# A change to a kernel

A Trainium2 kernel in raw Bass for eight cores. Each change is traced through the code before it is run; then its result is given, and at the end why.

## The inputs

From the reference program:

~~~python
kernel_name = 'mk_conv_preact_d2_conv_nhwc192_r2_f5de6b'
~~~

The reference program's inputs, by name, type and shape, before any split over the cores:

~~~text
x: float32 [16, 32, 32, 96]
L0_conv_Wq: float32 [96, 8, 32]
L0_conv_bq: float32 [8, 32]
L0_conv_Wk: float32 [98, 8, 32]
L0_conv_bk: float32 [8, 32]
L0_conv_Wv: float32 [98, 8, 32]
L0_conv_bv: float32 [8, 32]
L0_conv_Wo: float32 [8, 32, 96]
L0_conv_bo: float32 [96]
L1_conv_A: float32 [96, 96]
L1_conv_Bv: float32 [96]
L1_conv_Cv: float32 [96]
L1_conv_Dv: float32 [96]
L1_conv_res_scale: float32 [1]
~~~

## The kernel

This version passes the check below. Parts that the changes do not touch are left out, as marked.

~~~python
import concourse.bass as bass
from concourse import mybir
from contextlib import ExitStack
def after(eng, semaphore, count):
    if count > 0:
        eng.wait_ge(semaphore, count)
def scan_pieces(chunks, length, groups, ends_first):
    pieces, place, last = [], {}, length - 1
    def piece(name, powers, c0, c1, j, shift, src_j, *needs):
        place[name] = len(pieces)
        pieces.append((powers, c0, c1, j, shift, src_j, max([place[n] + 1 for n in needs], default=0)))
    def inside(c):
        return f"inside{next(n for n, (c0, c1) in enumerate(groups) if c0 <= c < c1)}.{last}"
    def end(c, powers):
        before = inside(0) if c == 1 else f"end{c - 1}"
# ... lines 16 to 33 left out
def conv_attention_scan(nc, ins, out, shape, heads, depth, groups):
    B, H, W, C = shape
    f32 = mybir.dt.float32
    ALU, ACT, AX = mybir.AluOpType, mybir.ActivationFunctionType, mybir.AxisListType
    P = 128
    N_TOK = H * W
    HP, WP = H + 2, W + 2
    BR, BC = 4, 8
    KR, KC = BR + 2, BC + 2
    NB, NQ, NK, KPAD = W // BC, BR * BC, KR * KC, 64
    STRIPS = H // BR
    SLOTS = B * STRIPS
    HG = heads // 2
    QC = NB * NQ
    CA = C + 3
    NSEQ = H + W + 2
    CHUNK = 4
# ... lines 51 to 53 left out
    NJ = N_TOK // P
    K_ROWS = [[(0, 6), (6, 8), (14, 10), (24, 10)], [(0, 10), (10, 12), (22, 12)]]
    VALUE_BUFS = 3
    V_ROWS, V_PAIRS = [(0, 12), (12, 24), (24, HP)], NB // 2
    V_KEYS = KC * max(r1 - r0 for r0, r1 in V_ROWS)
    WIN_SLOTS = [-1, 0, 3, 7, 8, 10]
    V_SLOTS = [0, 1, 1, 2, 4, 5, 7, 8, 9, 10, 11, 12]
# ... lines 61 to 64 left out
    y_v = out.rearrange("b h w c -> b (h w c)").rearrange("b (p n) -> b p n", p=P)
    PLACES = ("early", "mid", "late", "end")
    JOBS = {(-1, n): job for n, job in enumerate([("XT", 0, 0), ("XT", 0, 1), ("G1", 0), ("K", 0, 0, 0), ("K", 0, 0, 1)])}
    JOBS |= {(0, "early"): ("K", 0, 1, 0), (0, "mid"): ("K", 0, 1, 1), (1, "mid"): ("K", 0, 2, 0), (2, "early"): ("K", 0, 2, 1),
             (2, "end"): ("XT", 1, 0), (3, "early"): ("XT", 1, 1), (3, "late"): ("K", 0, 3, 0), (4, "early"): ("K", 0, 3, 1),
             (5, "mid"): ("G1", 1), (7, "early"): ("K", 1, 0, 0), (7, "mid"): ("K", 1, 0, 1),
# ... lines 71 to 95 stand in the diff
        wo = sb("wo", [P, 2, C])
        rows_in = sb("rows_in", [2, heads * depth + W + H])
        wv_rows, pos = rows_in[:, 0:heads * depth], rows_in[:, heads * depth:]
        wv_pos = sb("wv_pos", [P, 2, 2])
        drift = sb("drift", [2, C])
        lines = sb("lines", [C, W + H])
# ... lines 102 to 105 left out
        POWER = {1: A1, 2: A2, 3: A3, 4: A4}
        vecs = sb("vecs", [C, 5])
        bvec, cvec, dvec, res_vec, bovec = (vecs[:, n:n + 1] for n in range(5))
        drvec, minus_b = made_vecs[:, 0:1], made_vecs[:, 1:2]
        by_token = sb("by_token", [P, 2, NJ * C])
# ... lines 111 to 117 stand in the diff
        q_sb = sb("q_sb", [P, 2, 2, QC])
        DS = depth + 1
        v_tok = sb("v_tok", [P, 2, NB, 2, HG, DS])
        v_sb = sb("v_sb", [P, VALUE_BUFS, NB, 2, HG, DS])
        mx = sb("mx", [P, 2, heads])
        rsum = sb("rsum", [P, 2, heads])
        probs = sb("probs", [P, 2, heads, KPAD])
        pt_sb = sb("pt_sb", [P, 2, HG, NB, NQ])
# ... lines 126 to 128 left out
        STATS2 = 4
        stats2 = sb("stats2", [C, 2, STATS2, 6])
        gn2 = sb("gn2", [C, 2, 4])
# ... lines 132 to 138 left out
        gain = sb("gain", [C, 2, 2])
        direct = sb("direct", [C, 2, 2, H])
        weighed_lines = sb("weighed_lines", [C, 2, H])
# ... lines 142 to 151 stand in the diff
        def count(s, g):
            return s + 1 + (g or 0)
        def heads_of(g):
# ... lines 155 to 172 stand in the diff
        turned, ot_ready = sem("turned"), sem("ot_ready")
        projected, x1_ready, q_done, q_ready = (sem(n) for n in ("projected", "x1_ready", "q_done", "q_ready"))
        v_done, v_ready = sem("v_done"), sem("v_ready")
        win_ready = sem("win_ready")
        v_loaded = [sem(f"v_loaded{n}") for n in range(VALUE_BUFS)]
        xp_ready, res_ready, scale2 = (sem(n) for n in ("xp_ready", "res_ready", "scale2"))
        stats1_done, guarded1, rstd1 = (sem(n) for n in ("stats1_done", "guarded1", "rstd1"))
        stats2_done, averaged2, guarded2, rstd2 = (sem(n) for n in ("stats2_done", "averaged2", "guarded2", "rstd2"))
        members_made = sem("members_made")
        g2_done = sem("g2_done")
# ... lines 183 to 195 left out
        y_ready = [sem("y_ready0"), sem("y_ready1")]
        y_pool = sem("y_pool")
        out_done = [sem("out_done0"), sem("out_done1")]
# ... lines 199 to 213 stand in the diff
        def key_part(i, part, keys):
            r0, n = K_ROWS[i][part]
            return keys.rearrange("p (r w) -> p r w", w=WP)[:, r0:r0 + n, :]
        def key_bank(i, part, bank):
            n = K_ROWS[i][part][1]
            return bank[:, 0:n * WP].rearrange("p (r w) -> p r w", w=WP)
        def value_parts(s):
            i, n = divmod(s, STRIPS)
            parts = [(len(V_ROWS) * i + g, max(r0, BR * n), min(r1, BR * n + KR)) for g, (r0, r1) in enumerate(V_ROWS)]
            return [p for p in parts if p[1] < p[2]]
        def loads_of(s):
            return 16 * sum(2 * len(value_parts(n)) for n in range(s % VALUE_BUFS, s + 1, VALUE_BUFS))
        def groups_at(slot):
# ... lines 227 to 238 stand in the diff
            return state[:, i].rearrange("c a j n -> c (a j) n")[:, t0:t1, W:W + H]
        def diagonal(i, k):
            return state[:, i].rearrange("c a j n -> c (a j) n")[:, :, W + H + k]
        POOL_CHUNKS = [[(0, 4), (4, 8)], [(0, 2), (2, 4), (4, 6)]]
        DVE_CHUNKS = (6, 8)
        POOL_ROWS = H // 2
# ... lines 245 to 278 left out
        def _(sp):
            sp.dma_start(ident, ins["constants"][:, 0:P]).then_inc(norm_in, 16)
            half = slice(NJ // 2 * C, NJ * C)
# ... lines 282 to 289 stand in the diff
            sp.dma_start(by_token[:, 1, :], x_v[1]).then_inc(x_loaded, 16)
            sp.dma_start(xp[C:CA, 1, :], ins["pos_k"]).then_inc(pos_in[1], 16)
            def load_values(s):
                after(sp, pv_done, s - VALUE_BUFS + 1)
                for g, r0, r1 in value_parts(s):
                    sp.wait_ge(v_ready, V_PAIRS * (g + 1))
                    n, first = divmod(s, STRIPS)[1], V_ROWS[g % len(V_ROWS)][0]
                    dst, src = KC * (r0 - BR * n), KC * (r0 - first)
                    for e in range(2):
                        sp.dma_start(v_sb[KPAD * e + dst:KPAD * e + dst + KC * (r1 - r0), s % VALUE_BUFS, :, e].rearrange("k b j d -> k b (j d)"),
                                     v_tok[src:src + KC * (r1 - r0), g % 2, :, e].rearrange("k b j d -> k b (j d)")).then_inc(v_loaded[s % VALUE_BUFS], 16)
            sp.wait_ge(values_zeroed, 1)
            sp.wait_ge(ones_made, 1)
            for s in range(SLOTS):
                load_values(s)
            for i in range(2):
                for u in range(2):
                    sp.wait_ge(out_copied[i], u + 1)
                    half = slice(NJ // 2 * C * u, NJ // 2 * C * (u + 1))
                    sp.dma_start(y_v[i][:, half], by_token[:, i, half]).then_inc(stored, 16)
            sp.wait_ge(stored, 16 * 4)
        @block.tensor
        def _(pe):
            def scores(s):
# ... lines 314 to 344 stand in the diff
                g, pair = divmod(m, V_PAIRS)
                i, part = divmod(g, len(V_ROWS))
                r0, r1 = V_ROWS[part]
                after(pe, v_ready, m)
                pe.wait_ge(win_ready, g + 1)
                for t in range(2):
                    dst = v_ps[0:KC * (r1 - r0), heads * depth * t:heads * depth * (t + 1)].rearrange("k (e j d) -> k e j d", e=2, d=depth)
                    done = nc.tensor.matmul(dst, xw[:, g % 2, 2 * pair + t, 0:KC * (r1 - r0)], wv.rearrange("c (j e d) -> c e j d", e=2, d=depth),
                                            start=True, stop=True)
                done.then_inc(v_done, 1)
            def transposes(s, g=None):
# ... lines 356 to 362 stand in the diff
                done.then_inc(transposed, 1)
            def weighted(s, g=None):
                pe.wait_ge(v_loaded[s % VALUE_BUFS], loads_of(s))
# ... lines 366 to 389 stand in the diff
                        pe.wait_ge(ot_ready, s + 1 + half)
                    done = nc.tensor.matmul(proj_bank(s), wo[:, half, :], ot_sb[:, s % 2, half, :],
                                            start=(half == 0), stop=(half == 1))
                done.then_inc(projected, 1)
            def group_statistics(bank, stats):
                stats = stats[:, :, :].rearrange("c k n -> c (k n)")
                n = stats.shape[1]
                for m in range(MEMBERS):
                    done = nc.tensor.matmul(bank[0:C, n * m:n * m + n], members[:, m, :], stats, start=True, stop=True)
                return done
            def run_job(job):
                bank = BANK_OF.get(job, job_ps)
                if job[0] == "XT":
                    i, u = job[1:]
                    for j in range(NJ // 2):
                        jj = u * (NJ // 2) + j
                        done = nc.tensor.transpose(bank[0:C, P * j:P * j + P], by_token[:, i, C * jj:C * jj + C], ident)
                elif job[0] == "K":
                    _, i, part, hg = job
                    done = nc.tensor.matmul(key_bank(i, part, bank), wk[:, P * hg:P * hg + P], key_part(i, part, xp[:, i, :]), start=True, stop=True)
                else:
                    done = group_statistics(bank, stats1 if job[0] == "G1" else stats2[:, job[1]])
                done.then_inc(job_done, 1)
            def job_slot(s, where):
                job = JOBS.get((s, where))
# ... lines 415 to 427 stand in the diff
                    pe.wait_ge(stats1_done, 2 * (i + 1))
                elif job[0] == "G2":
                    pe.wait_ge(stats2_done, STATS2 * (i + 1))
                elif job[0] == "K":
                    pe.wait_ge(xp_ready, 2 * i + 2)
                run_job(job)
            def power_round(r):
                if r:
                    pe.wait_ge(power_made, r)
                else:
                    pe.wait_ge(scan_in, SCAN_IN)
                for n, (_, left, right) in enumerate(ROUNDS[r]):
                    dst = scan_ps[0:C, C * n:C * n + C]
                    if left is None:
                        done = nc.tensor.transpose(dst, powers[:, right, :], ident[0:C, 0:C])
# ... lines 443 to 445 left out
            def scan_product(i, p):
# ... lines 447 to 458 left out
                for j, power in enumerate(terms):
                    done = nc.tensor.matmul(scan_bank(i, p)[:, :, j, :], powers[:, POWER[power], :], state[:, i, c0 - shift:c1 - shift, src_j, :],
                                            start=True, stop=True)
                done.then_inc(scan_mm[i], 1)
            def out_transposes(i, u):
                pe.wait_ge(y_ready[i], u + 1)
                after(pe, y_pool, i * u)
                for j in range(NJ // 2):
                    done = nc.tensor.transpose(OUT_BANKS[i][u][:, C * j:C * j + C], y_cm[:, i, u * (NJ // 2) + j, :], ident[0:C, 0:C])
                done.then_inc(out_done[i], 1)
            def keep_busy(n, bank):
                for _ in range(n):
                    nc.tensor.matmul(bank[:, 0:P], blank[:, :], blank[:, :], start=True, stop=True)
            pe.wait_ge(blank_zeroed, 1)
            keep_busy(7, pt_ps)
            pe.wait_ge(norm_in, 16)
            for u in range(2):
# ... lines 476 to 488 stand in the diff
            for g in range(2):
                done = nc.tensor.matmul(scan_ps[0:2, 0:C], wv_pos[:, g, :], wo[:, g, :], start=(g == 0), stop=(g == 1))
            done.then_inc(drift_done, 1)
            keep_busy(1, pt_ps)
            pe.wait_ge(weights_in, 16)
            pe.wait_ge(pos_in[0], 16)
            pe.wait_ge(borders_zeroed, 1)
            pe.wait_ge(xp_ready, 1)
            run_job(("K", 0, 0, 0))
# ... lines 498 to 504 stand in the diff
                scores(s)
                for k in pieces_at(s, 1):
                    scan_product(0, k)
# ... lines 508 to 512 left out
                    weighted(s - 2)
                for k in pieces_at(s, 2):
                    scan_product(0, k)
# ... lines 516 to 521 stand in the diff
                for m in pairs_at(s)[-1:]:
                    values(m)
                if 1 <= s < LAST:
                    transposes(s - 1)
                for k in pieces_at(s, 3):
                    scan_product(0, k)
# ... lines 528 to 535 stand in the diff
                    turn(s - 2)
                job_slot(s, "end")
                if POWER_SLOT <= s < POWER_SLOT + len(ROUNDS):
                    power_round(s - POWER_SLOT)
            weighted(LAST - 1)
# ... lines 541 to 546 left out
            turn(LAST, 0)
            scan_product(0, next(rest))
            turn(LAST, 1)
            project(LAST - 1)
# ... lines 551 to 559 stand in the diff
            for u in range(2):
                out_transposes(0, u)
            keep_busy(6, scan_ps)
# ... lines 563 to 565 left out
        def _(act):
            def windows(g):
                i, part = divmod(g, len(V_ROWS))
                r0, r1 = V_ROWS[part]
# ... lines 570 to 572 left out
                src = bass.AP(tensor=first.tensor, offset=first.offset, ap=[first.ap[0], [BC, NB], [WP, r1 - r0], [1, KC]])
                nc.scalar.activation(xw[:, g % 2, :, 0:KC * (r1 - r0)].rearrange("p b (r w) -> p b r w", w=KC), src, ACT.Copy).then_inc(win_ready, 1)
            def exps(s, g=None):
                act.wait_ge(shifted, count(s, g))
                pr = probs[:, s % 2, heads_of(g), 0:NK]
                nc.scalar.activation(pr, pr, ACT.Exp, scale=SCALE).then_inc(exped, 1)
# ... lines 579 to 585 stand in the diff
                readers = [s for s in range(SLOTS) if g - 2 in [part[0] for part in value_parts(s)]]
                for s in readers[-VALUE_BUFS:]:
                    act.wait_ge(v_loaded[s % VALUE_BUFS], loads_of(s))
                act.wait_ge(v_done, m + 1)
                nc.scalar.activation(v_tok[0:n, g % 2, 2 * pair:2 * pair + 2].rearrange("k b e j d -> k (b e j) d")[:, :, 0:depth],
                                     v_ps[0:n, :].rearrange("k (h d) -> k h d", d=depth), ACT.Copy)\
                    .then_inc(v_ready, 1)
            def pt_copy(s, g=None):
                after(act, pv_done, s - 1)
                act.wait_ge(transposed, count(s, g))
# ... lines 596 to 598 left out
            def ot_copy(s, g=None):
                after(act, projected, s - 1)
                act.wait_ge(turned, count(s, g))
                h0, h1 = (0, 2) if g is None else (g, g + 1)
                nc.scalar.activation(ot_sb[:, s % 2, h0:h1].rearrange("p g q -> p (g q)"), ot_bank(g)[:, QC * h0:QC * h1], ACT.Copy).then_inc(ot_ready, 1)
            def drain_job(job):
                bank = BANK_OF.get(job, job_ps)
                act.wait_ge(job_done, done_at(job))
                if job[0] == "XT":
# ... lines 608 to 630 stand in the diff
                tokens = x1[:, i, :].rearrange("c (h w) -> c w h", w=W)
                nc.scalar.activation(rows(i, t0, t1), tokens[:, t0:t1], ACT.Identity, bias=b_bv[:, i, :], scale=s_bv[:, i, :])\
                    .then_inc(in_act[i], 1)
            def own_part(i):
                act.wait_ge(gain_ready, i + 1)
                nc.scalar.activation(own[:, i, :], x1[:, i, :], ACT.Identity, bias=gain[:, i, 1:2], scale=gain[:, i, 0:1]).then_inc(own_ready[i], 1)
            def weigh_down(i, c0, c1):
                act.wait_ge(scan_add[i], pieces_through(PIECES[i], c1 - 1))
                after(act, down_pool[0], i * len(POOL_CHUNKS[0]))
                dst = weighed[:, 0, chunk_rows(c0, c1)].rearrange("c (h w) -> c h w", w=W)
                nc.scalar.activation(dst, down(i, c0, c1), ACT.Copy, scale=cvec).then_inc(down_weighed[i], 1)
            def weigh_along(i, c0, c1):
                act.wait_ge(scan_add[i], len(PIECES[i]) if c1 == CHUNKS else pieces_through(PIECES[i], c1 - 1))
                after(act, y_ready[0], 2 * i)
                dst = weighed[:, 1, :].rearrange("c (h w) -> c h w", w=W)[:, :, CHUNK * c0:CHUNK * c1]
                nc.scalar.activation(dst, along(i, c0, c1), ACT.Copy, scale=cvec).then_inc(along_weighed[i], 1)
            def out_copy(i, u):
                act.wait_ge(out_done[i], u + 1)
                n = NJ // 2 * C
# ... lines 650 to 682 stand in the diff
                if s >= 3:
                    ot_copy(s - 3)
                if s == SCAN_FROM:
                    scan_inputs(0, 0, HALF)
                    scan_inputs(0, HALF, H)
# ... lines 688 to 727 left out
                    out_copy(i, u)
        @block.vector
# ... lines 730 to 737 stand in the diff
                after(dve, shifted, s - 1)
                nc.vector.tensor_reduce(mx[:, s % 2, heads_of(g)], probs[:, s % 2, heads_of(g), 0:NK], AX.X, ALU.max).then_inc(maxed, 1)
            def normalize_heads(s, g=None):
                order = "p (h d) -> p h d"
                by_heads = o_bank(g)[:, 0:heads * DS].rearrange(order, d=DS)[:, heads_of(g)]
                dve.wait_ge(pv_done, count(s, g))
                nc.vector.reciprocal(rsum[:, s % 2, heads_of(g)].unsqueeze(2), by_heads[:, :, depth:DS]).then_inc(recipd, 1)
                after(dve, turned, s - 1)
                dve.wait_ge(recipd, count(s, g))
                o_heads = by_heads[:, :, 0:depth]
                nc.vector.tensor_tensor(o_sb[:, s % 2, :].rearrange(order, d=depth)[:, heads_of(g)], o_heads,
                                        rsum[:, s % 2, heads_of(g)].unsqueeze(2).broadcast_to(list(o_heads.shape)), ALU.mult).then_inc(o_ready, 1)
# ... lines 750 to 759 left out
            def moments2(i, k):
                n = N_TOK // STATS2
                dve.wait_ge(x1_ready, STRIPS * i + (k + 1) * STRIPS // STATS2)
                nc.vector.bn_stats(stats2[:, i, k, :], x1[:, i, n * k:n * k + n]).then_inc(stats2_done, 1)
            def group_moments(gn, bank, parts, averaged, made):
                nc.vector.bn_aggr(gn[:, 0:2], bank[0:C, 0:MEMBERS * parts * 6]).then_inc(averaged[0], 1)
                dve.wait_ge(*averaged)
                nc.vector.tensor_scalar(gn[:, 2:3], gn[:, 1:2], EPS, None, ALU.add).then_inc(made, 1)
            def normalize(i, part):
                r0, r1 = NORM_ROWS[part]
                dve.wait_ge(rstd1, i + 1)
                nc.vector.tensor_scalar(xp_img[i][0:C, 1 + r0:1 + r1, 1:W + 1], x_cm[:, W * r0:W * r1].rearrange("c (h w) -> c h w", w=W),
                                        gn1[:, 0:1], gn1[:, 3:4], ALU.subtract, ALU.mult).then_inc(xp_ready, 1)
            def drain_keys(job):
# ... lines 774 to 794 stand in the diff
                dve.wait_ge(rstd2, i + 1)
                nc.vector.scalar_tensor_tensor(b_bv[:, i, :], gn[:, 3:4], minus_b, mean2[:, i, :], ALU.mult, ALU.mult)
                nc.vector.tensor_tensor(s_bv[:, i, :], gn[:, 3:4], bvec, ALU.mult)
                nc.vector.tensor_tensor(s_dr[:, i, :], gn[:, 3:4], drvec, ALU.mult).then_inc(scale2, 1)
# ... lines 799 to 803 left out
            def scan_sum(i, p):
                dve.wait_ge(scan_mm[i], p + 1)
                terms, c0, c1, j = PIECES[i][p][:4]
                dst = state[:, i, c0:c1, j:j + len(terms), :]
# ... lines 808 to 822 left out
            def add_down(i, c0, c1):
                dve.wait_ge(scan_add[i], pieces_through(PIECES[i], c1 - 1))
                dve.wait_ge(own_ready[i], 1)
                part = own[:, i, chunk_rows(c0, c1)].rearrange("c (h w) -> c h w", w=W)
                nc.vector.scalar_tensor_tensor(part, down(i, c0, c1), cvec, part, ALU.mult, ALU.add).then_inc(down_dve, 1)
            def finish(u):
                dve.wait_ge(lines_added[1], 2)
                dve.wait_ge(along_weighed[1], len(ALONG_CHUNKS[1]) - 1 + u)
                part = slice(0, H if u == 0 else POOL_ROWS)
                nc.vector.tensor_tensor(y_half(1, u)[:, part], half_of(weighed[:, 1, :], u)[:, part], half_of(own[:, 1, :], u)[:, part], ALU.add)\
                    .then_inc(y_ready[1], 1)
            def power_copy(r):
                dve.wait_ge(power_done, r + 1)
                first, n = ROUNDS[r][0][0], len(ROUNDS[r])
# ... lines 837 to 858 stand in the diff
                for p in pieces_at(s, 0):
# ... lines 860 to 866 stand in the diff
                    dve.wait_ge(borders_zeroed, 2)
                    normalize(1, 0)
# ... lines 869 to 899 left out
                if s == 4:
                    nc.vector.tensor_tensor(drvec, dvec, res_vec, ALU.add)
                    nc.vector.tensor_scalar(minus_b, bvec, -1.0, None, ALU.mult).then_inc(dr_made, 1)
# ... lines 903 to 910 left out
            add_residual(LAST - 1)
            add_residual(LAST)
# ... lines 913 to 919 stand in the diff
                scan_inputs(1, CHUNK * c0, CHUNK * c1)
                if n == 0:
                    nc.vector.tensor_scalar(diagonal(1, 1), x1[:, 1, LINES[1]], mean2[:, 1, :], s_bv[:, 1, :], ALU.subtract, ALU.mult)\
# ... lines 923 to 935 left out
        def _(pool):
# ... lines 937 to 958 left out
            def add_lines(source):
                for k, line in enumerate(LINES):
                    nc.gpsimd.tensor_tensor(own[:, 0, line], own[:, 0, line], source[:, k, :], ALU.add).then_inc(lines_added[0], 1)
            def finish(u):
                pool.wait_ge(along_weighed[0], len(ALONG_CHUNKS[0]))
                pool.wait_ge(lines_added[0], 4)
# ... lines 965 to 978 stand in the diff
            nc.gpsimd.memset(xp[0:C, 1, :], 0.0).then_inc(borders_zeroed, 1)
            nc.gpsimd.memset(v_tok[:, :, :, :, :, depth:DS], 1.0).then_inc(ones_made, 1)
            nc.gpsimd.memset(v_sb[:, :, :, :, :, :], 0.0).then_inc(values_zeroed, 1)
            shift(0)
            pool.wait_ge(lines_made, 1)
            of_columns, of_rows = lines[:, 0:W].unsqueeze(1), lines[:, W:W + H].unsqueeze(2)
            nc.gpsimd.tensor_tensor(fixed[:, :].rearrange("c (h w) -> c h w", w=W), of_columns.broadcast_to([C, H, W]),
                                    of_rows.broadcast_to([C, H, W]), ALU.add).then_inc(fixed_made, 1)
            pool.wait_ge(fixed_made, 1)
            for s in range(1, SLOTS):
                for g in halves(s):
# ... lines 990 to 998 stand in the diff
                if s == 6:
                    residual(1)
                if s == LAST:
# ... lines 1002 to 1004 left out
                if s == NORM2_SLOT + 1:
                    pool.wait_ge(guarded2, 1)
# ... lines 1007 to 1009 left out
            pool.wait_ge(guarded2, 2)
# ... lines 1011 to 1036 left out
    mask = _np.full((br * bc, pad), -1e30)
    mask[:, :kr * kc] = _np.where(near.reshape(br * bc, kr * kc), 0, -1e30)
    rows, cols = _np.meshgrid(_np.arange(-1, h + 1) - (h - 1) / 2, _np.arange(-1, w + 1) - (w - 1) / 2, indexing="ij")
# ... lines 1040 to 1053 left out
    heads, depth = given["L0_conv_bq"].shape
# ... lines 1055 to 1059 left out
    wv, wo = given["L0_conv_Wv"].reshape(-1, hd), given["L0_conv_Wo"].reshape(2, hd // 2, c)
# ... lines 1061 to 1076 left out
~~~

## The check

Each version is built for the chip and then run in the instruction-level simulator with its race detector on. The run must end, and the outputs must be finite and agree with the reference within bounds. A version can fail by a data race, a semaphore race, a deadlock, NaN or inf, wrong values, a read of memory that it has not written, or a refusal by the build. The simulator fills memory that was never written with NaN and refuses most reads of bytes that still belong to an earlier tile.

## Change 1, to the kernel above

~~~diff
--- before.py
+++ after.py
@@ -71,25 +71,24 @@
              (8, "early"): ("K", 1, 1, 0), (8, "mid"): ("K", 1, 1, 1), (10, "early"): ("K", 1, 2, 0), (10, "mid"): ("K", 1, 2, 1),
              (11, "early"): ("G2", 0)}
     ORDER = sorted(JOBS, key=lambda at: (at[0], PLACES.index(at[1]) if at[0] >= 0 else at[1]))
-    def drains(job):
-        if job[:3] == ("K", 0, 0):
-            return 0
-        return 2 if job[0] == "K" else 1
+    def drained_by_act(job):
+        return job[0] == "XT" or (job[0] == "K" and job[3] == 0)
     def done_at(job):
         return [JOBS[at] for at in ORDER].index(job) + 1
-    def drained_at(job, this=1):
-        return sum(drains(JOBS[at]) for at in ORDER[:done_at(job) - 1 + this])
+    def drains_to(job):
+        return sum(drained_by_act(JOBS[at]) == drained_by_act(job) for at in ORDER[:done_at(job)])
     ctx = ExitStack()
     with ctx:
         def sb(name, dims, dt=f32):
             return ctx.enter_context(nc.sbuf_tensor(name, dims, dt))
-        def pb(name):
-            return ctx.enter_context(nc.psum_tensor(name, [P, 512], f32))
+        def pb(name, banks=1):
+            return ctx.enter_context(nc.psum_tensor(name, [P, 512 * banks], f32))
         def sem(name):
             return ctx.enter_context(nc.semaphore(name))
         fixed_in = sb("fixed_in", [P, P + KPAD])
         ident = fixed_in[:, 0:P]
         members = sb("members", [C, MEMBERS, C])
+        parity = sb("parity", [P, 2])
         mask = fixed_in[:, P:P + NK].unsqueeze(1).broadcast_to([P, heads, NK])
         weights = sb("weights", [CA, 3, heads * depth])
         wk, wq, wv = (weights[:, n, :] for n in range(3))
@@ -111,7 +110,7 @@
         x_cm = sb("x_cm", [C, N_TOK])
         xp = sb("xp", [CA, 2, HP * WP])
         x_res = sb("x_res", [C, 2, N_TOK])
-        k_bd = sb("k_bd", [P, 2, 2, HG, HP * WP])
+        k_bd = sb("k_bd", [P, 2, 2, 2, HP * WP])
         stats1 = sb("stats1", [C, 2, 6])
         gn1 = sb("gn1", [C, 4])
         xw = sb("xw", [CA, 2, NB, V_KEYS])
@@ -142,10 +141,11 @@
         own = sb("own", [C, 2, N_TOK])
         weighed = sb("weighed", [C, 2, N_TOK])
         y_cm = sb("y_cm", [C, 2, NJ, P])
-        score_ps, pt_ps, o_ps, ot_ps, scan_ps, qo_ps, v_ps, job_ps = (
-            pb(n) for n in ("score_ps", "pt_ps", "o_ps", "ot_ps", "scan_ps", "qo_ps", "v_ps", "job_ps"))
-        SCAN_BANKS = [[scan_ps], [v_ps, score_ps, ot_ps]]
-        OUT_BANKS = [[job_ps, pt_ps], [qo_ps, o_ps]]
+        score_ps = pb("score_ps", 2)
+        score_banks = [score_ps[:, 0:512], score_ps[:, 512:1024]]
+        pt_ps, op_ps, qt_ps, scan_ps, v_ps, job_ps = (pb(n) for n in ("pt_ps", "op_ps", "qt_ps", "scan_ps", "v_ps", "job_ps"))
+        SCAN_BANKS = [[scan_ps], [v_ps, score_banks[0], qt_ps, score_banks[1]]]
+        OUT_BANKS = [[job_ps, pt_ps], [qt_ps, op_ps]]
         LAST = SLOTS - 1
         def halves(s):
             return (0, 1) if s == LAST else (None,)
@@ -155,18 +155,22 @@
             return slice(0, heads) if g is None else slice(HG * g, HG * g + HG)
         def pairs_of(g):
             return range(HG) if g is None else range(HG // 2 * g, HG // 2 * (g + 1))
-        def score_bank(g):
-            return v_ps if g == 1 else score_ps
+        def scores_of(g):
+            banks = score_ps[:, :].rearrange("p (r h k) -> p r h k", r=2, k=KPAD)[:, :, 0:HG, 0:NK]
+            return banks if g is None else banks[:, g:g + 1]
+        def by_bank(ap, g):
+            n = 2 if g is None else 1
+            return ap.rearrange("p (r h) k -> p r h k", r=n)
         def pt_bank(g):
             return job_ps if g == 1 else pt_ps
         def o_bank(g):
-            return o_ps if g is None else score_bank(g)
+            return op_ps if g is None else score_banks[g]
         def ot_bank(g):
-            return ot_ps if g is None else pt_bank(g)
+            return qt_ps[:, 2 * QC:4 * QC] if g is None else pt_bank(g)
         def proj_bank(s):
-            return o_ps[0:C, 0:QC] if s == LAST else qo_ps[0:C, 2 * QC:3 * QC]
+            return v_ps[0:C, 0:QC] if s in (LAST - 2, LAST) else op_ps[0:C, 3 * QC:4 * QC]
         NORM_ROWS = [(0, 2 * BR + 1), (2 * BR + 1, H)]
-        BANK_OF = {("XT", 0, 1): score_ps, ("K", 0, 0, 1): pt_ps, ("K", 0, 1, 1): scan_ps} | {("K", 1, part, 1): scan_ps for part in range(len(K_ROWS[1]))}
+        BANK_OF = {("XT", 0, 1): score_banks[0], ("K", 0, 0, 1): pt_ps, ("K", 0, 1, 1): scan_ps} | {("K", 1, part, 1): scan_ps for part in range(len(K_ROWS[1]))}
         masked, scored, maxed, shifted, exped, recipd = (sem(n) for n in ("masked", "scored", "maxed", "shifted", "exped", "recipd"))
         ones_made = sem("ones_made")
         transposed, pt_ready, pv_done, o_ready = (sem(n) for n in ("transposed", "pt_ready", "pv_done", "o_ready"))
@@ -199,15 +203,14 @@
         out_copied = [sem("out_copied0"), sem("out_copied1")]
         stored = sem("stored")
         power_done, power_made = sem("power_done"), sem("power_made")
-        first_keys = [sem("first_keys0"), sem("first_keys1")]
-        job_done, job_drained = sem("job_done"), sem("job_drained")
+        job_done, act_drained, dve_drained = sem("job_done"), sem("act_drained"), sem("dve_drained")
+        parity_made = sem("parity_made")
         x_halves, x_loaded = [sem("x_halves0"), sem("x_halves1")], sem("x_loaded")
         norm_in, mask_in, weights_in, drift_in, scan_in = (sem(n) for n in ("norm_in", "mask_in", "weights_in", "drift_in", "scan_in"))
         pos_in = [sem("pos_in0"), sem("pos_in1")]
         values_zeroed, pads_zeroed, borders_zeroed = (sem(n) for n in ("values_zeroed", "pads_zeroed", "borders_zeroed"))
         blank_zeroed = sem("blank_zeroed")
-        DRIFT_IN, SCAN_IN = 32, 32
-        keys_zeroed = [sem("keys_zeroed0"), sem("keys_zeroed1")]
+        DRIFT_IN, SCAN_IN = 80, 32
         drift_done, drift_made, lines_made, fixed_made = (sem(n) for n in ("drift_done", "drift_made", "lines_made", "fixed_made"))
         dr_made = sem("dr_made")
         xp_img = [xp[:, i, :].rearrange("p (h w) -> p h w", w=WP) for i in range(2)]
@@ -227,12 +230,12 @@
             return [g for g in range(len(WIN_SLOTS)) if WIN_SLOTS[g] == slot]
         def pairs_at(slot):
             return [m for m in range(len(V_SLOTS)) if V_SLOTS[m] == slot]
-        def act_heads(job):
-            if job == ("K", 0, 1, 1):
-                return HG - 1
-            return HG // 2 if job[1] == 0 else HG - 1 - job[3]
+        def drained(job):
+            return act_drained if drained_by_act(job) else dve_drained
         def by_head(scores):
             return scores.rearrange("p (h k) -> p h k", k=KPAD)
+        def pair_at(j):
+            return 2 * (j % 2) + j // 2
         def columns(i, t0, t1):
             return state[:, i].rearrange("c a j n -> c (a j) n")[:, t0:t1, 0:W]
         def rows(i, t0, t1):
@@ -282,8 +285,12 @@
             sp.dma_start(by_token[:, 0, half], x_v[0][:, half]).then_inc(x_halves[1], 16)
             sp.dma_start(weights[:, :, :].rearrange("c k n -> c (k n)"), ins["weights"]).then_inc(weights_in, 16)
             sp.dma_start(xp[C:CA, 0, :], ins["pos_k"]).then_inc(pos_in[0], 16)
-            sp.dma_start(rows_in[:, :], ins["rows"]).then_inc(drift_in, 16)
-            sp.dma_start(wo[:, :, :].rearrange("p g c -> p (g c)"), ins["wo"]).then_inc(drift_in, 16)
+            for r in range(2):
+                sp.dma_start(wv_rows[:, P * r:P * r + P].rearrange("c (g n) -> c g n", g=2), ins["rows"][:, 0:heads * depth].rearrange("c (g r n) -> c r g n", g=2, r=2)[:, r])\
+                    .then_inc(drift_in, 16)
+            sp.dma_start(pos, ins["rows"][:, heads * depth:]).then_inc(drift_in, 16)
+            for hg in range(2):
+                sp.dma_start(wo[2 * depth * hg:2 * depth * (hg + 1)], ins["wo"].rearrange("(r n) (g c) -> n g r c", r=2, g=2)[:, hg]).then_inc(drift_in, 16)
             sp.dma_start(fixed_in[:, P:], ins["constants"][:, P:]).then_inc(mask_in, 16)
             sp.dma_start(vecs[:, :], ins["vectors"]).then_inc(scan_in, 16)
             sp.dma_start(powers[:, A1, :], ins["A"]).then_inc(scan_in, 16)
@@ -314,31 +321,25 @@
                 i, n = divmod(s, STRIPS)
                 pe.wait_ge(q_ready, s + 1)
                 after(pe, masked, s)
-                if s == LAST:
-                    pe.wait_ge(v_ready, len(V_SLOTS))
                 needed = next(p for p, (r0, rows_) in enumerate(K_ROWS[i]) if BR * n + KR <= r0 + rows_)
-                pe.wait_ge(job_drained, drained_at(("K", i, needed, 1)))
                 for hg in range(2):
-                    if s == 0:
-                        pe.wait_ge(first_keys[hg], 2)
-                    for b in range(NB):
-                        keys = k_bd[:, i, hg].rearrange("p h (r w) -> p h r w", w=WP)
-                        keys = keys[:, :, BR * n:BR * n + KR, BC * b:BC * b + KC]
-                        bank = score_bank(hg) if s == LAST else score_ps
-                        dst = bank[NQ * b:NQ * b + NQ, 256 * hg:256 * hg + 256]
-                        dst = by_head(dst)[:, :, 0:NK].rearrange("p h (r w) -> p h r w", w=KC)
-                        done = nc.tensor.matmul(dst, q_sb[:, s % 2, hg, NQ * b:NQ * b + NQ], keys, start=True, stop=True)
-                    if hg in halves(s):
-                        done.then_inc(scored, 1)
-                if s != LAST:
-                    done.then_inc(scored, 1)
+                    pe.wait_ge(drained(("K", i, needed, hg)), drains_to(("K", i, needed, hg)))
+                    for r in range(2):
+                        part = slice(2 * depth * r, 2 * depth * (r + 1))
+                        for b in range(NB):
+                            keys = k_bd[part, i, hg].rearrange("p h (r w) -> p h r w", w=WP)
+                            keys = keys[:, :, BR * n:BR * n + KR, BC * b:BC * b + KC]
+                            dst = score_banks[r][NQ * b:NQ * b + NQ, 2 * KPAD * hg:2 * KPAD * (hg + 1)]
+                            dst = by_head(dst)[:, :, 0:NK].rearrange("p h (r w) -> p h r w", w=KC)
+                            done = nc.tensor.matmul(dst, q_sb[part, s % 2, hg, NQ * b:NQ * b + NQ], keys, start=True, stop=True)
+                done.then_inc(scored, 1)
             def queries(s):
                 i, n = divmod(s, STRIPS)
-                after(pe, x1_ready, s - 4)
+                after(pe, ot_ready, s - 3)
                 pe.wait_ge(xp_ready, 2 * i + (1 if n < 2 else 2))
                 src = xp_img[i][:, 1 + BR * n:1 + BR * n + BR, 1:W + 1].rearrange("p r (b c) -> p b r c", c=BC)
                 for hg in range(2):
-                    dst = qo_ps[:, QC * hg:QC * hg + QC].rearrange("p (b r c) -> p b r c", b=NB, c=BC)
+                    dst = qt_ps[:, QC * hg:QC * hg + QC].rearrange("p (b r c) -> p b r c", b=NB, c=BC)
                     done = nc.tensor.matmul(dst, wq[:, P * hg:P * hg + P], src, start=True, stop=True)
                 done.then_inc(q_done, 1)
             def values(m):
@@ -356,7 +357,7 @@
                 pe.wait_ge(exped, count(s, g))
                 after(pe, pt_ready, s)
                 if g == 1:
-                    pe.wait_ge(job_drained, drained_at(JOBS[ORDER[-1]]))
+                    pe.wait_ge(drained(JOBS[ORDER[-1]]), drains_to(JOBS[ORDER[-1]]))
                 for j in pairs_of(g):
                     src = probs[:, s % 2, 2 * j:2 * j + 2, :].rearrange("p h k -> p (h k)")
                     done = nc.tensor.transpose(pt_bank(g)[:, P * j:P * j + P], src, ident)
@@ -366,24 +367,29 @@
                 pe.wait_ge(pt_ready, count(s, g))
                 if g is None:
                     after(pe, o_ready, s)
+                    after(pe, x1_ready, s - 1)
                 else:
                     pe.wait_ge(masked, count(s, g))
                 for j in pairs_of(g):
                     for b in range(NB):
                         done = nc.tensor.matmul(o_bank(g)[NQ * b:NQ * b + NQ, 2 * DS * j:2 * DS * (j + 1)],
-                                                pt_sb[:, s % 2, j, b, :], v_sb[:, s % VALUE_BUFS, b, :, j, :], start=True, stop=True)
+                                                pt_sb[:, s % 2, j, b, :], v_sb[:, s % VALUE_BUFS, b, :, pair_at(j), :], start=True, stop=True)
                 done.then_inc(pv_done, 1)
             def turn(s, g=None):
                 pe.wait_ge(o_ready, count(s, g))
                 if g is None:
                     after(pe, ot_ready, s)
+                    pe.wait_ge(q_ready, min(s + 4, SLOTS))
                 for half in range(2) if g is None else [g]:
                     done = nc.tensor.transpose(ot_bank(g)[:, QC * half:QC * half + QC], o_sb[:, s % 2, P * half:P * half + P], ident)
                 done.then_inc(turned, 1)
             def project(s):
-                pe.wait_ge(q_ready, min(s + 5, SLOTS))
-                after(pe, x1_ready, s if s != LAST else 0)
-                if s == LAST:
+                after(pe, x1_ready, s if s != LAST else LAST - 1)
+                if s < LAST - 2:
+                    pe.wait_ge(o_ready, s + 2)
+                if s == LAST - 2:
+                    pe.wait_ge(v_ready, len(V_SLOTS))
+                if s == LAST - 1:
                     pe.wait_ge(o_ready, LAST)
                 for half in range(2):
                     if half in halves(s) or half == 0:
@@ -415,13 +421,12 @@
                 if job is None:
                     return
                 i = job[1]
-                if job[0] == "K" and i == 1 and job[3] == 1:
-                    pe.wait_ge(job_drained, drained_at(("K", 1, job[2], 0), 0))
+                bank = BANK_OF.get(job, job_ps)
+                before = [JOBS[at] for at in ORDER[:done_at(job) - 1] if BANK_OF.get(JOBS[at], job_ps) is bank]
+                if before:
+                    pe.wait_ge(drained(before[-1]), drains_to(before[-1]))
+                if i == 1 and bank is scan_ps:
                     pe.wait_ge(power_made, len(ROUNDS))
-                elif job[:2] != ("K", 0):
-                    pe.wait_ge(job_drained, drained_at(job, 0))
-                elif job[2] >= 2:
-                    pe.wait_ge(job_drained, drained_at(job, 0))
                 if job[0] == "XT":
                     pe.wait_ge(x_loaded, 16)
                 elif job[0] == "G1":
@@ -476,13 +481,13 @@
                 pe.wait_ge(x_halves[u], 16)
                 run_job(("XT", 0, u))
             keep_busy(2, pt_ps)
-            pe.wait_ge(job_drained, 1)
+            pe.wait_ge(act_drained, drains_to(("XT", 0, 0)))
             pe.wait_ge(members_made, 1)
             pe.wait_ge(stats1_done, 2)
             run_job(("G1", 0))
             pe.wait_ge(drift_in, DRIFT_IN)
             for g in range(2):
-                done = nc.tensor.transpose((o_ps, ot_ps)[g][:, 0:2], wv_rows[:, P * g:P * g + P], ident[0:2, 0:2])
+                done = nc.tensor.transpose((op_ps, qt_ps)[g][:, 0:2], wv_rows[:, P * g:P * g + P], ident[0:2, 0:2])
             done.then_inc(drift_done, 1)
             keep_busy(2, pt_ps)
             pe.wait_ge(drift_made, 1)
@@ -498,7 +503,7 @@
             queries(0)
             run_job(("K", 0, 0, 1))
             pe.wait_ge(drift_made, 2)
-            nc.tensor.matmul(ot_ps[0:C, 0:W + H], drift[:, :], pos[:, :], start=True, stop=True).then_inc(drift_done, 1)
+            nc.tensor.matmul(op_ps[0:C, 0:W + H], drift[:, :], pos[:, :], start=True, stop=True).then_inc(drift_done, 1)
             for s in range(SLOTS):
                 for k in pieces_at(s, 0):
                     scan_product(0, k)
@@ -516,6 +521,7 @@
                 if s + 1 < SLOTS:
                     queries(s + 1)
                 if s == 2:
+                    pe.wait_ge(lines_made, 1)
                     weighted(0)
                 job_slot(s, "early")
                 job_slot(s, "mid")
@@ -528,8 +534,6 @@
                 if s >= 3:
                     project(s - 3)
                 job_slot(s, "late")
-                if s == 2:
-                    pe.wait_ge(lines_made, 1)
                 if s == LAST:
                     transposes(s, 0)
                 if s >= 2:
@@ -551,9 +555,9 @@
             project(LAST)
             scan_product(0, next(rest))
             pe.wait_ge(stats2_done, 2 * STATS2)
-            group_statistics(ot_ps, stats2[:, 1]).then_inc(g2_done, 1)
+            group_statistics(op_ps, stats2[:, 1]).then_inc(g2_done, 1)
             scan_product(0, next(rest))
-            keep_busy(4, qo_ps)
+            keep_busy(4, job_ps)
             scan_product(0, next(rest))
             for p in range(len(PIECES[1])):
                 scan_product(1, p)
@@ -579,7 +583,7 @@
             def q_copy(s):
                 after(act, scored, s - 1)
                 act.wait_ge(q_done, s + 1)
-                nc.scalar.activation(q_sb[:, s % 2].rearrange("p g q -> p (g q)"), qo_ps[:, 0:2 * QC], ACT.Copy).then_inc(q_ready, 1)
+                nc.scalar.activation(q_sb[:, s % 2].rearrange("p g q -> p (g q)"), qt_ps[:, 0:2 * QC], ACT.Copy).then_inc(q_ready, 1)
             def v_copy(m):
                 g, pair = divmod(m, V_PAIRS)
                 n = KC * (V_ROWS[g % len(V_ROWS)][1] - V_ROWS[g % len(V_ROWS)][0])
@@ -608,23 +612,19 @@
                     u = job[2]
                     dst = x_cm[:, :].rearrange("c (p j) -> c p j", j=NJ)[:, :, u * (NJ // 2):(u + 1) * (NJ // 2)]
                     src = bank[0:C, :].rearrange("c (j p) -> c p j", p=P)
-                    nc.scalar.activation(dst, src, ACT.Copy).then_inc(job_drained, 1)
+                    nc.scalar.activation(dst, src, ACT.Copy).then_inc(act_drained, 1)
                 else:
                     _, i, part, hg = job
-                    drained = first_keys[hg] if job[:3] == ("K", 0, 0) else job_drained
-                    for h in range(act_heads(job)):
-                        rows_ = slice(depth * h, depth * h + depth)
-                        done = nc.scalar.activation(key_part(i, part, k_bd[rows_, i, hg, h, :]), key_bank(i, part, bank[rows_]), ACT.Copy)
-                    done.then_inc(drained, 1)
+                    for e in range(2):
+                        done = nc.scalar.activation(key_part(i, part, k_bd[:, i, hg, e, :]), key_bank(i, part, bank), ACT.Copy, scale=parity[:, e:e + 1])
+                    done.then_inc(act_drained, 1)
             def job_slot(s, where):
                 job = JOBS.get((s, where), ("none",))
-                if job[0] not in ("XT", "K"):
+                if job[0] not in ("XT", "K") or not drained_by_act(job):
                     return
                 if job == ("XT", 1, 0):
                     act.wait_ge(xp_ready, 2)
                     act.wait_ge(res_ready, 1)
-                if job == ("K", 1, 0, 0):
-                    act.wait_ge(keys_zeroed[1], 4)
                 drain_job(job)
             def scan_inputs(i, t0, t1):
                 act.wait_ge(scale2, i + 1)
@@ -650,33 +650,28 @@
                 nc.scalar.activation(by_token[:, i, u * n:u * n + n], OUT_BANKS[i][u][:, 0:n], ACT.Copy).then_inc(out_copied[i], 1)
             half = slice(0, NJ // 2 * C)
             act.dma_start(by_token[:, 0, half], x_v[0][:, half]).then_inc(x_halves[0], 16)
-            act.wait_ge(pads_zeroed, 2)
-            zero = probs[:, 0, 0, 0:1]
-            nc.scalar.activation(k_bd[:, 0, 1, 2:4].rearrange("p h n -> p (h n)"), zero.broadcast_to([P, 2 * HP * WP]), ACT.Copy)\
-                .then_inc(keys_zeroed[0], 1)
             act.wait_ge(stats1_done, 1)
             drain_job(("XT", 0, 0))
             act.wait_ge(stats1_done, 2)
             drain_job(("XT", 0, 1))
             act.wait_ge(drift_done, 1)
             for g in range(2):
-                done = nc.scalar.activation(wv_pos[:, g, :], (o_ps, ot_ps)[g][:, 0:2], ACT.Copy)
+                done = nc.scalar.activation(wv_pos[:, g, :], (op_ps, qt_ps)[g][:, 0:2], ACT.Copy)
             done.then_inc(drift_made, 1)
             act.wait_ge(drift_done, 2)
             nc.scalar.activation(drift[:, :], scan_ps[0:2, 0:C], ACT.Copy, scale=-1.0).then_inc(drift_made, 1)
             act.wait_ge(pos_in[0], 16)
             act.wait_ge(borders_zeroed, 1)
-            act.wait_ge(keys_zeroed[0], 4)
+            act.wait_ge(parity_made, 1)
             drain_job(("K", 0, 0, 0))
             q_copy(0)
-            drain_job(("K", 0, 0, 1))
             windows(0)
             act.wait_ge(pos_in[1], 16)
             act.wait_ge(borders_zeroed, 2)
             act.wait_ge(scan_in, SCAN_IN)
             act.wait_ge(drift_done, 3)
-            nc.scalar.activation(lines[:, 0:W], ot_ps[0:C, 0:W], ACT.Identity, bias=bovec)
-            nc.scalar.activation(lines[:, W:W + H], ot_ps[0:C, W:W + H], ACT.Copy).then_inc(lines_made, 1)
+            nc.scalar.activation(lines[:, 0:W], op_ps[0:C, 0:W], ACT.Identity, bias=bovec)
+            nc.scalar.activation(lines[:, W:W + H], op_ps[0:C, W:W + H], ACT.Copy).then_inc(lines_made, 1)
             for s in range(SLOTS):
                 for g in groups_at(s):
                     windows(g)
@@ -730,8 +725,8 @@
         def _(dve):
             def add_mask(s, g=None):
                 after(dve, transposed, s - 1)
-                dve.wait_ge(scored, count(s, g))
-                nc.vector.tensor_tensor(probs[:, s % 2, heads_of(g), 0:NK], by_head(score_bank(g))[:, heads_of(g), 0:NK], mask[:, heads_of(g)], ALU.add)\
+                dve.wait_ge(scored, s + 1)
+                nc.vector.tensor_tensor(by_bank(probs[:, s % 2, heads_of(g), 0:NK], g), scores_of(g), by_bank(mask[:, heads_of(g)], g), ALU.add)\
                     .then_inc(masked, 1)
             def maxima(s, g=None):
                 dve.wait_ge(masked, count(s, g))
@@ -774,21 +769,18 @@
                 _, i, part, hg = job
                 bank = BANK_OF.get(job, job_ps)
                 dve.wait_ge(job_done, done_at(job))
-                drained = first_keys[hg] if job[:3] == ("K", 0, 0) else job_drained
-                for h in range(act_heads(job), HG):
-                    rows_ = slice(depth * h, depth * h + depth)
-                    done = nc.vector.tensor_copy(key_part(i, part, k_bd[rows_, i, hg, h, :]), key_bank(i, part, bank[rows_]))
-                done.then_inc(drained, 1)
+                r0, n = K_ROWS[i][part]
+                dst = k_bd[:, i, hg, :, WP * r0:WP * (r0 + n)]
+                nc.vector.tensor_tensor(dst, bank[:, 0:WP * n].unsqueeze(1).broadcast_to([P, 2, WP * n]),
+                                        parity[:, :].unsqueeze(2).broadcast_to([P, 2, WP * n]), ALU.mult).then_inc(dve_drained, 1)
             def job_slot(s, where):
                 job = JOBS.get((s, where), ("none",))
-                if job[0] == "K":
-                    if job == ("K", 1, 0, 0):
-                        dve.wait_ge(keys_zeroed[1], 4)
+                if job[0] == "K" and not drained_by_act(job):
                     drain_keys(job)
                 elif job[0] in ("G1", "G2"):
                     dve.wait_ge(job_done, done_at(job))
                     gn, parts, made = (gn1, 2, guarded1) if job[0] == "G1" else (gn2[:, job[1], :], STATS2, guarded2)
-                    group_moments(gn, job_ps, parts, (job_drained, drained_at(job)), made)
+                    group_moments(gn, job_ps, parts, (dve_drained, drains_to(job)), made)
             def scales(i):
                 gn = gn2[:, i, :]
                 dve.wait_ge(dr_made, 1)
@@ -837,22 +829,21 @@
                 assert [x[0] for x in ROUNDS[r]] == list(range(first, first + n))
                 nc.vector.tensor_copy(powers[:, first:first + n, :].rearrange("c k n -> c (k n)"), scan_ps[0:C, 0:C * n]).then_inc(power_made, 1)
             nc.vector.memset(blank[:, :], 0.0).then_inc(blank_zeroed, 1)
-            nc.vector.memset(k_bd[:, 0, 0, 0:3], 0.0).then_inc(keys_zeroed[0], 1)
             dve.wait_ge(norm_in, 16)
+            nc.vector.tensor_reduce(parity[:, :], ident.rearrange("p (a e d) -> p e a d", e=2, d=depth), AX.XY, ALU.add).then_inc(parity_made, 1)
             of_group = ident[0:C, 0:C].rearrange("p (g m) -> p m g", m=MEMBERS).unsqueeze(3)
             nc.vector.tensor_copy(members[:, :, :].rearrange("p m (g k) -> p m g k", k=MEMBERS),
                                   of_group.broadcast_to([C, MEMBERS, groups, MEMBERS])).then_inc(members_made, 1)
-            for u, bank in enumerate((job_ps, score_ps)):
+            for u, bank in enumerate((job_ps, score_banks[0])):
                 dve.wait_ge(job_done, u + 1)
                 nc.vector.bn_stats(stats1[:, u, :], bank[0:C, :]).then_inc(stats1_done, 1)
-            dve.wait_ge(job_drained, drained_at(("XT", 0, 1)))
+            dve.wait_ge(act_drained, drains_to(("XT", 0, 1)))
             dve.wait_ge(job_done, done_at(("G1", 0)))
-            group_moments(gn1, job_ps, 2, (job_drained, drained_at(("G1", 0))), guarded1)
+            group_moments(gn1, job_ps, 2, (dve_drained, drains_to(("G1", 0))), guarded1)
             dve.wait_ge(borders_zeroed, 1)
             normalize(0, 0)
             normalize(0, 1)
-            dve.wait_ge(keys_zeroed[0], 4)
-            drain_keys(("K", 0, 0, 0))
+            dve.wait_ge(parity_made, 1)
             drain_keys(("K", 0, 0, 1))
             dve.wait_ge(mask_in, 16)
             for s in range(SLOTS):
@@ -860,7 +851,7 @@
                     scan_sum(0, p)
                 if s in (4, 5):
                     u = s - 4
-                    dve.wait_ge(job_drained, drained_at(("XT", 1, u)))
+                    dve.wait_ge(act_drained, drains_to(("XT", 1, u)))
                     nc.vector.bn_stats(stats1[:, u, :], x_cm[:, :].rearrange("c (p j) -> c p j", j=NJ)[:, :, NJ // 2 * u:NJ // 2 * (u + 1)])\
                         .then_inc(stats1_done, 1)
                 if s == 6:
@@ -913,7 +904,7 @@
             moments2(1, 3)
             scan_sum(0, next(rest))
             dve.wait_ge(g2_done, 1)
-            group_moments(gn2[:, 1, :], ot_ps, STATS2, (averaged2, 1), guarded2)
+            group_moments(gn2[:, 1, :], op_ps, STATS2, (averaged2, 1), guarded2)
             scan_sum(0, next(rest))
             scales(1)
             for n, (c0, c1) in enumerate(SCAN_GROUPS):
@@ -965,14 +956,11 @@
                 nc.gpsimd.tensor_tensor(y_half(0, u), half_of(weighed[:, 1, :], u), half_of(own[:, 0, :], u), ALU.add).then_inc(y_ready[0], 1)
             def residual(i):
                 if i == 1:
-                    pool.wait_ge(job_drained, drained_at(("XT", 1, 1)))
+                    pool.wait_ge(act_drained, drains_to(("XT", 1, 1)))
                 nc.gpsimd.tensor_tensor(x_res[:, i, :], x_cm[:, :], fixed[:, :], ALU.add).then_inc(res_ready, 1)
             nc.gpsimd.memset(minus_half[:, :], -0.5).then_inc(pads_zeroed, 1)
             nc.gpsimd.memset(probs[:, :, :, :], 0.0).then_inc(pads_zeroed, 1)
-            nc.gpsimd.memset(k_bd[:, 0, 1, 0:2], 0.0).then_inc(keys_zeroed[0], 1)
             nc.gpsimd.memset(xp[0:C, 0, :], 0.0).then_inc(borders_zeroed, 1)
-            nc.gpsimd.memset(k_bd[:, 0, 0, 3:4], 0.0).then_inc(keys_zeroed[0], 1)
-            KEYS1_ZEROED_AT = [2, 3, 4, 6]
             pool.wait_ge(pads_zeroed, PADS)
             pool.wait_ge(guarded1, 1)
             inverse_root(gn1, rstd1)
@@ -990,9 +978,6 @@
                     shift(s, g)
                 if s == 1:
                     residual(0)
-                if s in KEYS1_ZEROED_AT:
-                    n = KEYS1_ZEROED_AT.index(s)
-                    nc.gpsimd.memset(k_bd[:, 1, n // 2, 2 * (n % 2):2 * (n % 2) + 2], 0.0).then_inc(keys_zeroed[1], 1)
                 if s == 5:
                     pool.wait_ge(guarded1, 2)
                     inverse_root(gn1, rstd1)
~~~

### Trace

1. The diff, in order.
 - Job accounting: `job_drained` and `first_keys` become `act_drained` and `dve_drained`; `drained_by_act`, `drains_to` are new.
 - `pb` takes `banks`; `parity` [P,2] is new; `k_bd` becomes [P,2,2,2,HP*WP].
 - PSUM: `score_ps` has two banks; `op_ps` and `qt_ps` replace `o_ps`, `ot_ps`, `qo_ps`. `SCAN_BANKS`, `OUT_BANKS`, `BANK_OF` and `proj_bank` move.
 - DMAs: `wv_rows` in two permuted pieces, `pos`, `wo` in two; `DRIFT_IN` 80.
 - PE: `scores` on 64-row halves, waits in `queries`, `weighted`, `turn`, `project`, `job_slot`; `pair_at`.
 - ACT and DVE: key drains multiply by `parity`; `add_mask` reads both banks; keys memsets go.

2. PSUM count. `score_ps` 2, then `pt_ps, op_ps, qt_ps, scan_ps, v_ps, job_ps` 6: 8 banks of 2 KiB. It fits exactly. `k_bd` halves in SBUF; `parity` adds 8 bytes.

3. Shapes. P=128, `wk[:, P*hg:...]`, HG = heads//2, and the old drain used `depth*h` rows for h in 0..HG-1 with HG=4 (memsets `0:3`, `3:4`), so depth=32, heads=8. C is the conv's channel count; NB*NQ=QC=128, so NB=4, W=32. HP*WP is 34*WP if H=32: STRIPS=8, SLOTS=16, LAST=15. N_TOK=1024, NJ=8; by_token half is 4C ≤ 512.

4. Does the new key layout keep scores right? Each bank holds 128 rows: 4 heads of 32. `parity[p,e]` sums `ident` row p over columns (a,e,d) with d=32, e=2, a=2: it is 1 where (p//32)%2 = e. The rearrange to `p e a d` reduces XY over a,d, giving [P,2]. `k_bd[p,i,hg,e]` = key*parity. For row half r (64 rows), e picks head 4hg+2r+e. `dst` is bank r, columns 128hg + 64e. So bank r slot 2hg+e holds head 4hg+2r+e.

5. Probability index: `scores_of(None)` gives p r h k, h in 0:4, so probs head 4r+2hg+e. Pair j = 2r+hg holds real heads 4hg+2r+{0,1}, real pair 2hg+r. `pair_at(j)` = 2*(j%2)+j//2 = 2hg+r. This requires v's pair index over HG=4 to be the real pair: wv columns are `(j e d)`, so head 2j+e. Correct. The value output lands at 2*DS*j, so o_sb is in permuted order.

6. `wo` must follow. o_sb column is 128g + n', where g = r and n' = 64hg + (64 values of the real pair). Real hidden index is 128hg + 64r + n. Partition 64hg+n of `wo[:, g]`. Load: `wo[64hg:64hg+64]` from `ins["wo"].rearrange("(r n) (g c) -> n g r c", r=2, g=2)[:, hg]`. Host wo: reshape (2, hd//2, c), then an unseen transpose to [P, 2C] with p=(r n), column g=the 128-block. Source row 64r+n, block g'=hg, output [n, r, c]. That is real 128hg+64r+n at partition 64hg+n, slot r. Correct. `wv_rows`: destination 128r + 64g + n from source column 128g + 64r + n. Same order. The pair gives projection consistency.

7. DMA operands: destination `c (g n)` split into c g n with n=64; source after `[:, r]` is c g n. The `wo` destination is [64,2,C], source [64,2,C]. Balanced. Increment count: 2+1+2=5, 80. `DRIFT_IN` agrees. `pos` is waited through the same semaphore before the drift matmul.

8. Is the matmul legal on 64 rows? `q_sb[part]` and `k_bd[part]` start at 0 or 64, K=64; output partitions 32b, M=32. Row tiles 0 and 64. The Trainium skill's PSUM page says writes from different row tiles into one bank × quadrant collide; here r=0 writes `score_banks[0]` and r=1 `score_banks[1]`. For each bank only one row tile writes. Across hg, the same r returns to the same bank. Clean. The preceding users of bank 0: XT(0,1) with K=128 is a full row, long before.

9. Waits in `scores`. hg=0: `act_drained` ≥ `drains_to(("K",i,needed,0))`; hg=1: `dve_drained`. G1 and G2 count for DVE: not drained_by_act. In ORDER: XT,XT,G1,K0000,K0001. act: 1,2,-,3; dve: G1 1, K 2. `group_moments(..., (dve_drained, drains_to(G1)=1))` increments `averaged[0]` once. DVE G1 then K hg1. Both in issue order on each engine. Zero blocks of keys come from parity, so k_bd memsets are unneeded. Multiplying unread bank contents: only written columns n*WP. With WP=34, 10*34=340; 12 rows 408; within 512.

10. Drains on ACT need `parity` : `act.wait_ge(parity_made, 1)` precedes. DVE waits too. The `scale=parity[:, e:e+1]` with Copy: does Copy take a pointer scale? `weigh_down` uses `ACT.Copy, scale=cvec`, a [C,1] AP, in passing code. DVE: one PSUM input, one SBUF `parity`. Output [P,2,WP*n]; legal. `key_bank(i, part, bank)` on bank[:, ...] is fine.

11. Masks at s. `scores(s)` waits `masked ≥ s`, so both banks were read. At LAST, halves read bank g; increment `scored` once, `dve.wait_ge(scored, s+1)` =16. Who else waits `scored`? `q_copy` s-1 ≤ 14. Fine. The former `v_ready` wait leaves with `v_ps` as a score bank. `o_bank(g)` at LAST is `score_banks[g]`, with `masked ≥ count(15,g)` = 16, 17: bank g read. `mask` and `scores_of(g)` at g give r=1 → shape p 1 h k; `by_bank` n=1 gives p 1 4 k. Rearranging the broadcast mask with stride zero on (r h) splits; fine.

12. qt_ps: queries in columns 0:256, ot in 256:512. PE writes one half while ACT reads the other? `queries(s)` waits `ot_ready ≥ s-3`. At queries(s+1) during slot s: `ot_ready ≥ s-2`. turn(s-2) is issued at the end of slot s, so the last turn before queries(s+1) is turn(s-3), whose ot_copy gives count s-2. Closed. The previous queries' q_copy: scores(s) waited `q_ready ≥ s+1`. turn(s-2): `q_ready ≥ min(s+2,16)`, covering queries(s+1). Closed. At the last slot, turn(13) min(17,16)=16; fine.

13. Deadlock through that? q_copy(s+1) needs `scored ≥ s`, already signalled, and ACT queue order: does an ACT item before q_copy(s+1) wait on turn(s-2)? ot_copy(s-3) waits turn(s-3), in slot s-1. Printed order is fine.

14. op_ps: weighted in 0:264 (8*33), projection 384:512, no overlap. weighted(s-2) in slot s needs `x1_ready ≥ s-3` and `o_ready ≥ s-2`. The last project before it is project(s-4) in slot s-1, giving count s-3. Closed. project(s-3) in slot s comes after weighted(s-2): DVE reads op_ps; project(k) waits `o_ready ≥ k+2`=s-1, covering normalize(s-2). Closed. The DVE order: normalize(s-2) must not wait on project(s-3)'s residual; add_residual(s-3) issued before normalize(s-2) on DVE would hang. Those DVE lines 869-899 are left out and unchanged. Old project(s-3) waited `q_ready` and not `o_ready`, so an order with add_residual(s-3) ahead of normalize(s-2) would have passed before. In slot s DVE: residual of s-3 requires project(s-3), printed after weighted(s-2) and transposes(s-1) on PE; a natural DVE order puts normalize first, as PE does. This cannot be decided from the shown lines.

15. Ends. project(12)=LAST-3 runs in slot 15 under `o_ready ≥ 14`. project(13)=LAST-2 goes to `v_ps`, waits all `v_ready`. project(14) to op_ps waits `o_ready ≥ 15`; DVE's `normalize_heads` of strip 14, after weighted(14), gives 15. project(15) in `v_ps`: `x1_ready ≥ 14`, closing project(13)'s read. `group_statistics(op_ps)` needs `stats2_done` 8, after all x1, so op_ps is drained. SCAN_BANKS[1] starts `v_ps`, after x1. `qt_ps` reuse: ot_copy(14) precedes project(14). OUT_BANKS likewise late. keep_busy(4, job_ps): `pt_bank(1)`/`ot_bank(1)` = job_ps; ot_copy(LAST,1) was waited in project(LAST).

16. Early pieces. drift matmul into `op_ps[0:C, 0:W+H]` after `drift_made ≥ 2`, whose first half read op_ps. weighted(0) at s==2 waits `lines_made`. Between, queries(0) writes qt_ps: `drift_made ≥ 1` cleared ACT's read. Closed. ("K",0,0,1) uses pt_ps; transposes(0) writes pt_ps after exped, which follows scores, which waited `dve_drained`. Bank 0 XT(0,1): scores(0) waits act 3, and DVE stats precede. G1 in job_ps then K0000 in job_ps: xp_ready follows the moments.

17. job_slot: `before[-1]` in the same bank. `is` compares views: `score_banks[0]` is one object; job_ps and scan_ps too. K(0,1,1) in scan_ps has `before` empty; scan_ps was read for drift, `drift_made ≥ 2` passed. i==1 scan_ps jobs wait `power_made`, and `before` gives K(0,1,1) or its kin; power_round(0) starting in scan_ps after K(0,1,1): scores of strip needing part 1 wait `dve_drained`; POWER_SLOT is left out. Previously the same score wait covered it.
 XT(1,0) overwrites x_cm after `xp_ready 2` and `res_ready 1`, unchanged. K(1,...) drains write `k_bd[:,1]`, unshared. stats1 for XT(1,u) waits `act_drained`; job_ps G1(1) waits for the drain of K(0,3,1).

18. Weighing: the numbers, permutations and bank hand-offs agree in every printed place. The riskiest new access is `project` into `op_ps` beside the value products, closed in the loop by `pe.wait_ge(o_ready, s + 2)` and `after(pe, x1_ready, s - 1)`; its remaining exposure is a hang if the unprinted DVE order were adverse. The forecast is a pass.

Verdict before the run: it passes the check (chance of passing: 77 in 100).

### Result

The version passed the check. It also gave the right result on a Trainium2 chip.

## Why change 1 passed

A near version failed with a data race:

~~~text
PsumBankConflict: PSUM bank conflict (core 0): DVE READ(op_ps) and the earlier PE WRITE(op_ps) both use PSUM bank 3, partitions 0-31, and nothing orders them: the earlier instruction is PE instruction #736 and engine DVE is only synchronized with PE instructions through #727.
Prior Instruction I-1234 :  PE Matmult out=[dt.float32@op_ps_set+66:[[512, 32], [1, 66]]] in=[dt.float32@v_sb_set+2178:[[3168, 128], [132, 2], [1, 33]], dt.float32@pt_sb_set+128:[[1024, 128], [1, 32]]] start_tensor_calc=True stop_tensor_calc=True tile_size=(128, 32) tile_position=(0, 0) 
[cut]
~~~

From that version to this one:

~~~diff
--- before.py
+++ after.py
@@ -368,5 +368,5 @@
                 if g is None:
                     after(pe, o_ready, s)
-                    after(pe, x1_ready, min(s, LAST - 2) - 1)
+                    after(pe, x1_ready, s - 1)
                 else:
                     pe.wait_ge(masked, count(s, g))
~~~

The tightest spot is `op_ps`, which now holds value products (columns 0:264) and projections (`op_ps[0:C, 3*QC:4*QC]`, columns 384:512) in one bank. Disjoint columns do not help: the PSUM page puts the hazard on bank × quadrant, and the message reports the same conflict on partitions 0-31.

Inside the loop, `weighted(s - 2)` follows `project(s - 4)`, and its `after(pe, x1_ready, s - 1)` gives exactly the count s-3 that ends the residual's read. The drain call `weighted(LAST - 1)` follows `project(12)`, issued in slot 15. `proj_bank(12)` is still `op_ps`, since only 13 and 15 go to `v_ps`. Here the line waits for 13, the count reached when strip 12's x1 is made.

The near version's `min(s, LAST - 2) - 1` gives 12, so strip 12's read stays unordered. The message fits s = 14. `pt_sb_set+128` is buffer 0, j = 1, b = 0, so s is even. `v_sb_set+2178` is 2·1056 + 66, so s % 3 = 2 and `pair_at(1)` = 2. `op_ps_set+66` is j = 1. Strips 2 and 8 match the offsets too, but the two versions differ only at 14. The DVE read is likely `add_residual` of strip 12; the message prints only `DVE READ(op_ps)`.

The other direction is held by `pe.wait_ge(o_ready, s + 2)` in `project` for the loop calls, and by `pe.wait_ge(o_ready, LAST)` for `project(LAST - 1)`.

The trace in hindsight. The forecast was right. Step 14 decided it, by pairing the `x1_ready` wait with the last projection into `op_ps`, and step 18 named that line. Step 14 worked only the loop calls. `weighted(14)` after the loop, whose last projection is `project(12)` and whose needed count is 13, was worked in neither step 14 nor step 15, and the near version breaks there.



Step 14 left the DVE order of residual and normalize open, because those lines are left out; the pass shows that it does not hang. Step 17 left `POWER_SLOT` open on the `scan_ps` hand-over; the pass reports no race there. Step 13 leaned on the printed order of the ACT queue, and the run shows no hang.

To carry over. When two kinds of PE output are moved into one PSUM bank, check each writer's wait against the latest other-kind result still being read, and do so separately for the calls after the loop.
